# A change to a kernel

A Trainium2 kernel in raw Bass. Each change is traced through the code before it is run; then its result is given, and at the end why.

## The inputs

From the reference program:

~~~python
kernel_name = 'mk_adaln_d1_jaxref_r8_2b9be3'
~~~

The reference program's inputs, by name, type and shape:

~~~text
L0_attn_x: float32 [8, 512, 128]
L0_attn_Wq: float32 [128, 128]
L0_attn_bq: float32 [128]
L0_attn_Wk: float32 [128, 128]
L0_attn_bk: float32 [128]
L0_attn_Wv: float32 [128, 128]
L0_attn_bv: float32 [128]
L0_attn_Wp: float32 [128, 128]
L0_attn_bp: float32 [128]
L0_ffn_shared_gate: float32 [256, 128]
L0_ffn_shared_up: float32 [256, 128]
L0_ffn_shared_down: float32 [128, 256]
L0_ffn_gate_w: float32 [8, 128, 256]
L0_ffn_up_w: float32 [8, 128, 256]
L0_ffn_down_w: float32 [8, 256, 128]
L0_ffn_router_w: float32 [8, 128]
L0_ffn_routing_bias: float32 [8]
L0_c: float32 [8, 128]
L0_wmod: float32 [128, 768]
~~~

## The kernel

This version passes the check below. Parts that the changes do not touch are left out, as marked.

~~~python
from contextlib import ExitStack
import concourse.bass as bass
from concourse import mybir
ALU = mybir.AluOpType
ACT = mybir.ActivationFunctionType
AX_X = mybir.AxisListType.X
F32 = mybir.dt.float32
BF16 = mybir.dt.bfloat16
P = 128
B, T, C = 8, 512, 128
H = 16
DH = C // H
TT = T // P
HG = 4
# ... lines 15 to 19 left out
E, I = 8, 256
IC = I // P
# ... lines 22 to 28 left out
U32 = mybir.dt.uint32
I32 = mybir.dt.int32
TOKENS = B * T
K_TOP = 2
REC = C + 2
# ... lines 34 to 50 stand in the diff
    with ctx:
        def sb(name, shape, dt=F32):
            return ctx.enter_context(nc.sbuf_tensor(name, shape, dt))
# ... lines 54 to 57 left out
        st_bank = [psum(f"st{i}", [P, T]) for i in range(2)]
        mx_bank = [psum(f"mx{i}", [P, 2, T]) for i in range(2)]
        pv_bank = psum("pv", [P, T])
        misc = psum("misc", [P, T])
# ... lines 62 to 71 left out
        ident = sb("ident", [P, P])
# ... lines 73 to 99 left out
        h2T = sb("h2T", [P, B * T])
# ... lines 101 to 107 left out
        shared_w = sb("shared_w", [P, 4, P])
# ... lines 109 to 122 left out
        next_row = [sb(f"next_row{i}", [P, E]) for i in range(2)]
# ... lines 124 to 137 left out
        rec = [sb(f"rec{i}", [P, K_TOP, TT, REC]) for i in range(2)]
# ... lines 139 to 159 stand in the diff
        nat = x1_flat[:, 2 * DIRECT * T:2 * DIRECT * T + 6 * C].rearrange("p (j c) -> p j c", c=C)
        direct = [[x1_flat[:, (DIRECT * i + g) * T:(DIRECT * i + g + 1) * T] for g in range(DIRECT)] for i in range(2)]
        silu_s = pt[0][:, 0:IC, :]
# ... lines 163 to 180 stand in the diff
        routed_dram = nc.dram_tensor("routed", (E * REGION + P, REC), F32).ap()
        result_dram = nc.dram_tensor("results", (K_TOP * TOKENS, C), F32).ap()
# ... lines 183 to 216 left out
        rows_ready = sem("rows_ready")
# ... lines 218 to 221 left out
        routed_loaded = sem("routed_loaded")
# ... lines 223 to 225 left out
        misc_free = sem("misc_free")
# ... lines 227 to 242 left out
        s_silu = sem("s_silu")
        s_act = sem("s_act")
        s_down = sem("s_down")
        s_gated = sem("s_gated")
        s_out = sem("s_out")
        table_chain = sem("table_chain")
        early_ready = sem("early_ready")
        tables_ready = sem("tables_ready")
        padding_written = sem("padding_written")
        xu_loaded = [sem(f"xu_loaded{i}") for i in range(RING)]
        xuT_full = sem("xuT_full")
        xuT_ready = sem("xuT_ready")
        gu_full = sem("gu_full")
        silu_ready = sem("silu_ready")
        act_ready = sem("act_ready")
        w_ready = sem("w_ready")
        yu_full = sem("yu_full")
        yu_ready = sem("yu_ready")
        yu_sent = [sem(f"yu_sent{i}") for i in range(RING)]
        results_loaded = [sem(f"results_loaded{i}") for i in range(B)]
# ... lines 263 to 292 left out
            def plus(self, k):
                return Batch(self.const + k, self.it)
        def use(b, what):
            if b.const == -1:
                return BEFORE.index(what)
            if b.const == 0:
                return len(BEFORE) + FIRST.index(what)
            steady = len(BEFORE) + len(FIRST) + min(b.n - 1, B - 3) * len(STEADY)
            if b.const < B - 2:
                return steady + STEADY.index(what)
            if b.const == B - 2:
                return steady + NEXT_TO_LAST.index(what)
            return steady + len(NEXT_TO_LAST) + LAST.index(what)
# ... lines 306 to 310 left out
        AHEAD, B0, B1, B_LAST = Batch(-1), Batch(0), Batch(1), Batch(B - 1)
        def batches(body):
# ... lines 313 to 315 left out
            body(B_LAST, False, True)
        def wide(b, n):
            return b.const == B - 1 and n >= SLOTS // 2
        def score_bank(b, n, hh):
# ... lines 320 to 327 stand in the diff
        def direct_fill(f):
# ... lines 329 to 365 left out
        def load_ones(eng, i):
            eng.dma_start(ks[i][MROW:STACK].rearrange("p h (r c) -> p (h r) c", c=P),
                          ones_bf[MROW:STACK, :].unsqueeze(1).to_broadcast([M_PARTS, H * TT, P])).then_inc(key_ones[i], 16)
        def fill_values(eng, i):
            eng.memset(vs[i][:], 0.0).then_inc(v_cleared[i], 1)
            eng.wait_ge(v_cleared[i], 1)
            eng.memset(value_rows(i, 0)[:, :, :, DH], 1.0).then_inc(v_ready[i], 1)
            eng.memset(value_rows(i, 1)[:, :, :, DH], 1.0).then_inc(v_ready[i], 1)
        def hold(eng, sem_, value):
            eng.wait_ge(sem_, value)
            if eng.engine == nc.gpsimd.engine:
# ... lines 377 to 388 stand in the diff
            sp.dma_start(x_in[:], x[0].rearrange("(p t) c -> p t c", p=P)).then_inc(x_in_loaded, 16)
# ... lines 390 to 397 left out
            sp.dma_start(nat[:, 4:6, :], sh_down.rearrange("c (j i) -> c j i", j=IC)).then_inc(shared_loaded, 16)
# ... lines 399 to 493 left out
            sp.dma_start(weights[:, :, 0:I], gate_w.rearrange("e c i -> c e i")).then_inc(routed_loaded, 16)
            sp.dma_start(weights[:, :, I:2 * I], up_w.rearrange("e c i -> c e i")).then_inc(routed_loaded, 16)
            for j in range(IC):
# ... lines 497 to 524 stand in the diff
            sp.wait_ge(out_stored, 16 * B)
            sp.wait_ge(q_stored, all_stored(B_LAST, 0))
            sp.wait_ge(k_stored, all_stored(B_LAST, 1))
        @block.gpsimd
        def _(pool):
            pool.memset(ident[:], 0.0).then_inc(setup_pool, 1)
            pool.wait_ge(setup_pool, 1)
            pool.affine_select(out=ident[:], in_=ident[:], compare_op=ALU.not_equal, fill=1.0, base=0,
                               pattern=[[-1, P]], channel_multiplier=1).then_inc(consts_ready, 1)
# ... lines 534 to 545 left out
            pool.affine_select(out=earlier_token[:], in_=ones_bf[:], compare_op=ALU.is_gt, fill=0.0, base=0,
                               pattern=[[1, P]], channel_multiplier=-1).then_inc(consts_ready, 1)
# ... lines 548 to 553 left out
            for k in range(RING):
                pool.memset(digit[:, k:k + 1], float(E ** k)).then_inc(consts_ready, 1)
            pool.memset(pad_row[:], 0.0).then_inc(pad_ready, 1)
            pool.wait_ge(pad_ready, 1)
# ... lines 558 to 564 stand in the diff
            pool.iota(home[:], pattern=[[TOKENS, K_TOP], [1, TT]], base=0, channel_multiplier=TT,
                      allow_small_or_imprecise_dtypes=True).then_inc(setup_pool, 1)
            def residual(b):
                ga = mod_now[b.par][:, 0, :]
                pool.wait_ge(mod_loaded[b.par], 16 * (b.half + 1))
                pool.tensor_tensor(bp_ga[:], bp_bc[:], ga, ALU.mult).then_inc(bp_ga_ready, 1)
                pool.tensor_tensor(wp_ga[:], wT[:, 3, :], ga, ALU.mult).then_inc(wp_ga_ready, 1)
# ... lines 572 to 587 left out
            def scatter_rows(b, i):
                k, t = i // TT, i % TT
                pool.indirect_dma_start(out=routed_dram, out_offset=bass.IndirectOffsetOnAxis(ap=row_u[:, k, t:t + 1], axis=0),
                                        in_=rec[b.par][:, k, t, :], in_offset=None).then_inc(scattered, 16)
# ... lines 592 to 600 left out
            def scatter(b):
                hold(pool, rows_ready, b.n + 1)
                for i in range(K_TOP * TT):
                    scatter_rows(b, i)
# ... lines 605 to 629 left out
            scatter(B_LAST.plus(-1))
# ... lines 631 to 647 stand in the diff
            act.dma_start(router_nat[:], router_w).then_inc(c_loaded, 16)
# ... lines 649 to 654 left out
            act.activation(router_T[:], misc[:, B:B + E], ACT.Copy).then_inc(misc_free, 1)
# ... lines 656 to 659 left out
            def project_in(b, done):
                act.wait_ge(misc_full, done + 1)
                nb = b.n % B
                act.activation(hT[:], misc[:], ACT.Identity, bias=mod_T[:, 0, bass.ds(nb, 1)],
                               scale=mod_T[:, 1, bass.ds(nb, 1)]).then_inc(misc_free, 1)
# ... lines 665 to 757 left out
                        evacuate_qk(b.plus(2), 1, use(b, "k"))
# ... lines 759 to 798 stand in the diff
                for t in range(TT):
                    dve.bn_stats(st[:, t, :], src(t)).then_inc(chain, 1)
                for t in range(TT):
                    hold(dve, chain, TT * b.n + t + 1)
                    dve.bn_aggr(mv[:, t, :], st[:, t, :]).then_inc(ready, 1)
# ... lines 804 to 811 left out
            def clean_weights(i):
                pair, base = slice(i, i + 2), 5 * (i // 2)
# ... lines 814 to 829 left out
            def layer_norm2(b):
                normalise(x1_tile(b), mv2, rstd2, rstd2_ready, ln2, ln2_ready, b)
            def maxima(fills):
                for f in fills:
                    b, g, hh, half = fill_of(f)
# ... lines 835 to 880 left out
            def choose(b):
                step = 2 + 2 * TT
# ... lines 883 to 906 left out
            def gate_modulation(done):
# ... lines 908 to 911 left out
                dve.scalar_tensor_tensor(gate_rows, gate_rows, -1.0, gate_rows, ALU.mult, ALU.max).then_inc(gate_chain, 1)
# ... lines 913 to 915 left out
                dve.scalar_tensor_tensor(gate_rows, gate_sign, -1.0, gate_rows, ALU.add, ALU.mult).then_inc(gates_ready, 1)
            count = [0]
            def step(ins):
                count[0] += 1
# ... lines 920 to 977 stand in the diff
            clean_weights(2)
# ... lines 979 to 986 left out
            def body(b, first, last):
                for n in range(SLOTS):
# ... lines 989 to 1015 left out
                        add_router_bias(b.plus(-1), use(b, "lg"))
# ... lines 1017 to 1026 stand in the diff
                        assign_rows(b.plus(-1), use(b, "rank"))
            batches(body)
            def shared_act(b, j):
# ... lines 1030 to 1042 stand in the diff
            shared_act(0, 0)
            normalise_y(B_LAST, YG - 1, use(B_LAST, "y1_last"))
            shared_act(0, 1)
            shared_act(1, 0)
            residual_sum(B_LAST, use(B_LAST, "out_last"))
# ... lines 1048 to 1107 stand in the diff
                ins.then_inc(out_chain, 1)
                dve.wait_ge(out_chain, chained[0])
            def add_results(b):
                dve.wait_ge(results_loaded[b], 16 * K_TOP)
                linked(dve.tensor_tensor(results[b][0], results[b][0], results[b][1], ALU.add))
            def gate_and_add(b):
                r, xb = results[b][0], x1[:, TT * b:TT * (b + 1), :]
                linked(dve.tensor_tensor(r, r, gb_bc[:, b:b + 1, :].to_broadcast([P, TT, C]), ALU.mult))
                dve.tensor_tensor(xb, xb, r, ALU.add).then_inc(out_ready, 1)
            def finish_first(b):
                add_results(b)
                gate_and_add(b)
            def finish(b):
# ... lines 1121 to 1148 stand in the diff
            def transposes(src):
                for t in range(TT):
                    last = pe.transpose(misc[:, t * P:(t + 1) * P], src(t), ident[:])
                return last
            def free(done):
                pe.wait_ge(misc_free, done)
# ... lines 1155 to 1194 left out
            def h2_T(b, done):
                free(done)
                pe.wait_ge(h2_ready, K_TOP * b.n + 1)
                transposes(lambda t: rec[b.par][:, 0, t, 0:C]).then_inc(misc_full, 1)
            def router_logits(done):
                free(done)
                for t in range(TT):
                    last = pe.matmul(misc[:, t * E:(t + 1) * E], h2T_now[:, t * P:(t + 1) * P], router_T[:],
                                     start=True, stop=True)
                last.then_inc(misc_full, 1)
            def ranks(b, done):
                free(done)
                pe.wait_ge(marks_ready, b.n + 1)
                pe.matmul(misc[:, 0:(TT + 1) * E], earlier_token[:], marks[:].rearrange("p t e -> p (t e)"), start=True, stop=True)
                for t in range(TT):
                    last = pe.matmul(misc[:, (t + 1) * E:(TT + 1) * E], ones_bf[:],
                                     marks[:, t:t + 1, :].to_broadcast([P, TT - t, E]), start=False, stop=True,
                                     skip_group_check=True)
                last.then_inc(misc_full, 1)
# ... lines 1214 to 1336 left out
            def body(b, first, last):
                for n in range(SLOTS):
# ... lines 1339 to 1363 left out
                    if n == 15 and not first:
# ... lines 1365 to 1374 stand in the diff
                pe.wait_ge(s_act, IC * (b + 1))
                if b >= 2:
# ... lines 1377 to 1383 stand in the diff
            pe.wait_ge(exp_done, HG * SLOTS * B)
            shared_up(0, 0)
            y_T(B_LAST, YG - 1, use(B_LAST, "y1_last"))
            shared_up(0, 1)
            all_y_T(use(B_LAST, "yT_last"))
            shared_up(1, 0)
# ... lines 1390 to 1443 stand in the diff
        "L0_ffn_gate_w", "L0_ffn_up_w", "L0_ffn_down_w", "L0_ffn_router_w", "L0_ffn_routing_bias",
# ... lines 1445 to 1458 left out
~~~

## The check

Each version is built for the chip and then run in the instruction-level simulator with its race detector on. The run must end, and the outputs must be finite and agree with the reference within bounds. A version can fail by a data race, a semaphore race, a deadlock, NaN or inf, wrong values, a read of memory that it has not written, or a refusal by the build. The simulator fills memory that was never written with NaN and refuses most reads of bytes that still belong to an earlier tile.

## Change 1, to the kernel above

~~~diff
--- before.py
+++ after.py
@@ -34,17 +34,17 @@
 REGION = TOKENS + P
 DIRECT = 1
 DIRECT_FILLS = DIRECT * 2 * HG
-UNITS = K_TOP * TOKENS // P + E
 RING = 8
-MOST_UNITS = K_TOP * TOKENS // P + E - 1
 WRING = 6
-ARING = 4
+ARING = 3
 FAR = 1 << 20
-EARLY = 40
-LATE = UNITS - EARLY
-FIRST_SHARED = 2
-H2T_AT, LOGITS_AT, LIKELIEST_AT, CHOOSE_AT, RANK_AT, SCATTER_AT = 8, 10, 12, 14, 16, 16
-TABLES_AT = 18
+PAIR = 2 * P
+EARLY_PAIRS, LATE_PAIRS = 16, 12
+PAIRS = EARLY_PAIRS + LATE_PAIRS
+UNITS = PAIRS + K_TOP * TOKENS // P + E - 1 - 2 * PAIRS
+LAST_TABLE = (UNITS - PAIRS + RING - 1) // RING * RING + RING - LATE_PAIRS % RING
+TABLE = PAIRS + LAST_TABLE
+FIRST_SHARED = 3
 def adaln_block(nc: bass.Bass, x, Wq, bq, Wk, bk, Wv, bv, Wp, bp, sh_gate, sh_up, sh_down,
                 gate_w, up_w, down_w, router_w, routing_bias, c, wmod, out):
     ctx = ExitStack()
@@ -139,21 +139,22 @@
         x1 = sb("x1", [P, B * TT, C])
         pad_row = sb("pad_row", [P, REC])
         first_row = sb("first_row", [P, E])
-        unit_start = sb("unit_start", [P, UNITS])
+        unit_start = sb("unit_start", [P, 2 * EARLY_PAIRS])
         earlier = sb("earlier", [P, E, E])
         padded = sb("padded", [P, E])
         padded_i = sb("padded_i", [P, E], I32)
         region_end = sb("region_end", [P, E])
         skip = sb("skip", [P, E])
-        taken = sb("taken", [P, E])
-        entered = sb("entered", [P, UNITS, E])
-        skipped = sb("skipped", [P, UNITS, E])
-        unit_f = sb("unit_f", [P, 2, UNITS])
-        unit_row = sb("unit_row", [P, UNITS], I32)
+        taken = [sb(f"taken{i}", [P, E]) for i in range(2)]
+        blocks = sb("blocks", [P, E])
+        entered = sb("entered", [P, LAST_TABLE, E])
+        skipped = sb("skipped", [P, LAST_TABLE, E])
+        unit_f = sb("unit_f", [P, 2, TABLE])
+        unit_row = sb("unit_row", [P, TABLE], I32)
         digit = sb("digit", [P, RING])
-        digits = sb("digits", [P, UNITS // RING, RING])
-        packed_f = sb("packed_f", [P, UNITS // RING])
-        turn_experts = sb("turn_experts", [P, UNITS // RING], I32)
+        digits = sb("digits", [P, TABLE // RING, RING])
+        packed_f = sb("packed_f", [P, TABLE // RING])
+        turn_experts = sb("turn_experts", [P, TABLE // RING], I32)
         end_row = sb("end_row", [P, E], I32)
         bias_direct = sb("bias_direct", [P, DIRECT, 2])
         x1_flat = x1[:].rearrange("p r c -> p (r c)")
@@ -163,18 +164,18 @@
         act_s = pt[1][:].rearrange("p (b j) t -> p b j t", b=2)
         gated = pt[0][:, 2, :].rearrange("p (t c) -> p t c", t=TT)
         odd_q, odd_k = (b[1].rearrange("p h t -> p (h t)").bitcast(F32) for b in (qs, ks))
-        xu = [odd_k[:, i * REC:(i + 1) * REC] for i in range(RING)]
-        y_u = [odd_q[:, i * C:(i + 1) * C] for i in range(RING)]
-        w_u = [xu[i][:, C:C + 1] for i in range(RING)]
-        home_u = sb("home_u", [P, RING], U32)
+        xu = [odd_k[:, 2 * i * REC:2 * (i + 1) * REC].rearrange("p (h c) -> p h c", h=2) for i in range(RING)]
+        y_u = [odd_q[:, 2 * i * C:2 * (i + 1) * C].rearrange("p (h c) -> p h c", h=2) for i in range(RING)]
+        home_u = sb("home_u", [P, RING, 2], U32)
         unit_a = vs[0][:].rearrange("p t h d -> p (t h d)")
         unit_b = vs[1][:].rearrange("p t h d -> p (t h d)")
-        xuT = [unit_a[:, i * P:(i + 1) * P] for i in range(2)]
-        silu_u = [unit_a[:, 2 * P + i * I:2 * P + (i + 1) * I] for i in range(2)]
-        act_u = [unit_b[:, i * I:(i + 1) * I] for i in range(ARING)]
         flat_pt = [b[:].rearrange("p h t -> p (h t)") for b in pt]
-        w_unit = [b[:, o:o + 3 * I] for b, o in ((unit_a, 2 * P + 2 * I), (unit_b, ARING * I), (flat_pt[1], 0), (flat_pt[1], 3 * I),
+        wide_u = IC * PAIR
+        silu_u = [unit_a[:, i * wide_u:(i + 1) * wide_u] for i in range(2)]
+        act_u = [unit_b[:, 0:wide_u], unit_b[:, wide_u:2 * wide_u], flat_pt[1][:, 6 * I:6 * I + wide_u]]
+        w_unit = [b[:, o:o + 3 * I] for b, o in ((unit_a, 2 * wide_u), (unit_b, 2 * wide_u), (flat_pt[1], 0), (flat_pt[1], 3 * I),
                                                  (flat_pt[0], 0), (flat_pt[0], 3 * I))]
+        xuT = [b[:, 2 * wide_u + 3 * I:2 * wide_u + 3 * I + PAIR] for b in (unit_a, unit_b)]
         results = [[(odd_q, odd_k)[b // (B // 2)][:, (2 * (b % (B // 2)) + k) * T:(2 * (b % (B // 2)) + k + 1) * T]
                     .rearrange("p (t c) -> p t c", t=TT) for k in range(K_TOP)] for b in range(B)]
         q_dram = [nc.dram_tensor(f"q_parts{i}", (PARTS, DH, H, T), BF16).ap() for i in range(2)]
@@ -320,8 +321,25 @@
             if wide(b, n) and hh >= 2:
                 return mx_bank[1][:, hh % 2, :]
             return st_bank[hh % 2][:]
-        def y_bank(slot):
-            return (pv_bank[:], mx_bank[1][:, 1, :])[slot % 2][:, 0:C]
+        def halves(u):
+            return 2 if u < PAIRS else 1
+        def sends(slot, before):
+            return sum(halves(u) for u in range(slot, before, RING))
+        def xT_bank(u):
+            return pv_bank[:, u % 2 * PAIR:u % 2 * PAIR + halves(u) * P]
+        def up_bank(u, which):
+            return mx_bank[u % 2][:, which, 0:halves(u) * I]
+        def y_bank(u):
+            return st_bank[u % 2][:, 0:halves(u) * C].rearrange("p (h c) -> p h c", h=halves(u))
+        def shared_bank(b, j, which):
+            if b < FIRST_SHARED:
+                return mx_bank[j][:, which, :]
+            turn = (IC * (b - FIRST_SHARED) + j) % 3
+            if turn == 0:
+                return (pv_bank, misc)[which][:]
+            return mx_bank[2 - turn][:, which, :]
+        def down_bank(b):
+            return st_bank[(b + 1) % 2]
         def fill_of(f):
             b, g = f // (2 * HG * G), f // (2 * HG) % G
             return Batch(b), g, f // 2 % HG, f % 2
@@ -377,12 +395,7 @@
                 eng.sem_inc(pool_held, 1)
         result_v = result_dram.rearrange("(k b p t) c -> p k b t c", k=K_TOP, b=B, p=P)
         out_v = out.rearrange("b (p t) c -> p b t c", p=P)
-        OUT_ORDER = (2, 0, 3, 1, 4, 5, 6, 7)
-        def load_results(eng, half):
-            for slot in range(RING):
-                eng.wait_ge(yu_sent[slot], 16 * len(range(slot, MOST_UNITS, RING)))
-            for b in OUT_ORDER:
-                eng.dma_start(results[b][half], result_v[:, half, b]).then_inc(results_loaded[b], 16)
+        OUT_ORDER = (3, 0, 4, 1, 5, 2, 6, 7)
         block = ctx.enter_context(nc.Block())
         @block.sync
         def _(sp):
@@ -497,28 +510,38 @@
                 sp.dma_start(weights[:, :, 2 * I + j * C:2 * I + (j + 1) * C], down_w[:, j * P:(j + 1) * P, :].rearrange("e i c -> i e c")).then_inc(routed_loaded, 16)
             sp.wait_ge(pad_ready, 2)
             sp.dma_start(routed_dram[E * REGION:E * REGION + P, :], pad_row[:]).then_inc(padding_written, 16)
-            def load_unit(u, slot, wait):
-                row = sp.value_load(unit_row[0:1, bass.ds(u, 1)], min_val=0, max_val=E * REGION)
-                if wait:
+            def load_unit(u):
+                slot, rows = u % RING, halves(u) * P
+                row = sp.value_load(unit_row[0:1, bass.ds(u, 1)], min_val=0, max_val=E * REGION + P - rows)
+                if u >= RING:
                     sp.wait_ge(yu_ready, u - RING + 1)
-                sp.dma_start(xu[slot], routed_dram[bass.ds(row, P), :]).then_inc(xu_loaded[slot], 16)
-            def pad_regions():
+                sp.dma_start(xu[slot][:, 0:halves(u), :], routed_dram[bass.ds(row, rows), :].rearrange("(h p) c -> p h c", p=P)
+                             ).then_inc(xu_loaded[slot], 16)
+            def pad_regions(experts):
                 sp.wait_ge(tables_ready, 1)
-                for e in range(E):
+                for e in experts:
                     row = sp.value_load(end_row[0:1, e:e + 1], min_val=e * REGION, max_val=e * REGION + TOKENS)
                     sp.dma_start(routed_dram[bass.ds(row, P), :], pad_row[:]).then_inc(padding_written, 16)
             sp.wait_ge(early_ready, 1)
             sp.wait_ge(rows_free, 2 + B - 2)
             sp.wait_ge(st_full, HG * SLOTS * B)
-            for u in range(MOST_UNITS):
-                if u == EARLY - RING:
-                    pad_regions()
-                if u == EARLY:
+            for u in range(UNITS):
+                if u == 13:
+                    pad_regions(range(0, E // 2))
+                if u == 14:
+                    pad_regions(range(E // 2, E))
+                if u == EARLY_PAIRS:
                     sp.wait_ge(padding_written, 16 * (E + 1))
                     sp.wait_ge(scattered, BATCH_ROWS * B)
                     sp.wait_ge(tables_ready, 2)
-                load_unit(u, u % RING, u >= RING)
-            load_results(sp, 0)
+                if u == PAIRS:
+                    sp.wait_ge(tables_ready, 3)
+                load_unit(u)
+            for slot in range(RING):
+                sp.wait_ge(yu_sent[slot], 16 * sends(slot, UNITS))
+            for b in OUT_ORDER:
+                for k in range(K_TOP):
+                    sp.dma_start(results[b][k], result_v[:, k, b]).then_inc(results_loaded[b], 16)
             for place, b in enumerate(OUT_ORDER):
                 sp.wait_ge(out_ready, place + 1)
                 sp.dma_start(out_v[:, b], x1[:, TT * b:TT * (b + 1), :]).then_inc(out_stored, 16)
@@ -558,7 +581,7 @@
             pool.memset(pad_row[:, C + 1:C + 2], float(FAR)).then_inc(pad_ready, 1)
             pool.iota(first_row[:], pattern=[[REGION, E]], base=0, channel_multiplier=0,
                       allow_small_or_imprecise_dtypes=True).then_inc(consts_ready, 1)
-            pool.iota(unit_start[:], pattern=[[P, UNITS]], base=0, channel_multiplier=0,
+            pool.iota(unit_start[:], pattern=[[P, 2 * EARLY_PAIRS]], base=0, channel_multiplier=0,
                       allow_small_or_imprecise_dtypes=True).then_inc(consts_ready, 1)
             pool.affine_select(out=earlier[:], in_=ones_bf[:, 0:E * E].rearrange("p (e f) -> p e f", e=E), compare_op=ALU.is_gt,
                                fill=0.0, base=0, pattern=[[1, E], [-1, E]], channel_multiplier=0).then_inc(consts_ready, 1)
@@ -631,17 +654,17 @@
             rstd(mv2, ve2, var2_ready, rstd2, rstd2_ready, stats2_ready, B_LAST)
             rows_scattered(B_LAST.plus(-1))
             modulate2(B_LAST)
-            def send_unit(u, slot):
+            def send_unit(u):
+                slot = u % RING
                 hold(pool, yu_ready, u + 1)
-                pool.indirect_dma_start(out=result_dram, out_offset=bass.IndirectOffsetOnAxis(ap=home_u[:, slot:slot + 1], axis=0),
-                                        in_=y_u[slot], in_offset=None, bounds_check=K_TOP * TOKENS - 1,
-                                        oob_is_err=False).then_inc(yu_sent[slot], 16)
-            for u in range(MOST_UNITS):
-                if u == SCATTER_AT:
-                    hold(pool, rows_ready, B)
-                if SCATTER_AT <= u < SCATTER_AT + K_TOP * TT:
-                    scatter_rows(B_LAST, u - SCATTER_AT)
-                send_unit(u, u % RING)
+                for h in range(halves(u)):
+                    pool.indirect_dma_start(out=result_dram, out_offset=bass.IndirectOffsetOnAxis(ap=home_u[:, slot, h:h + 1], axis=0),
+                                            in_=y_u[slot][:, h, :], in_offset=None, bounds_check=K_TOP * TOKENS - 1,
+                                            oob_is_err=False).then_inc(yu_sent[slot], 16)
+            for u in range(UNITS):
+                if u == 4:
+                    scatter(B_LAST)
+                send_unit(u)
         @block.scalar
         def _(act):
             act.dma_start(c_nat[:], c).then_inc(c_loaded, 16)
@@ -759,40 +782,47 @@
             batches(body)
             def shared_silu(b, j):
                 act.wait_ge(s_full, IC * b + j + 1)
-                act.activation(silu_s[:, j, :], mx_bank[j][:, 0, :], ACT.Silu).then_inc(s_silu, 1)
+                if b > FIRST_SHARED:
+                    act.wait_ge(s_act, IC * (b - 1) + j + 1)
+                act.activation(silu_s[:, j, :], shared_bank(b, j, 0), ACT.Silu).then_inc(s_silu, 1)
             evacuate_y(B_LAST, YG - 1)
             shared_silu(0, 0)
             shared_silu(0, 1)
             evacuate_yT(use(B_LAST, "yT_last"))
             shared_silu(1, 0)
             shared_silu(1, 1)
-            def unit_xT(u, slot):
+            shared_silu(2, 0)
+            shared_silu(2, 1)
+            def unit_xT(u):
                 act.wait_ge(xuT_full, u + 1)
-                act.activation(xuT[slot % 2], mx_bank[0][:, slot % 2, 0:P], ACT.Copy).then_inc(xuT_ready, 1)
-            def unit_silu(u, slot):
+                act.activation(xuT[u % 2][:, 0:halves(u) * P], xT_bank(u), ACT.Copy).then_inc(xuT_ready, 1)
+            def unit_silu(u):
                 act.wait_ge(gu_full, u + 1)
-                act.activation(silu_u[slot % 2], st_bank[slot % 2][:, 0:I], ACT.Silu).then_inc(silu_ready, 1)
-            def unit_y(u, slot):
+                act.activation(silu_u[u % 2][:, 0:halves(u) * I], up_bank(u, 0), ACT.Silu).then_inc(silu_ready, 1)
+            def unit_y(u):
                 act.wait_ge(yu_full, u + 1)
-                act.activation(y_u[slot], y_bank(slot), ACT.Copy, scale=w_u[slot]).then_inc(yu_ready, 1)
+                for h in range(halves(u)):
+                    last = act.activation(y_u[u % RING][:, h, :], y_bank(u)[:, h, :], ACT.Copy, scale=xu[u % RING][:, h, C:C + 1])
+                last.then_inc(yu_ready, 1)
             for u in range(2):
-                unit_xT(u, u)
-            for i in range(MOST_UNITS + 2):
-                if i < MOST_UNITS:
-                    unit_silu(i, i % RING)
-                if i + 2 < MOST_UNITS:
-                    unit_xT(i + 2, (i + 2) % RING)
+                unit_xT(u)
+            for i in range(UNITS + 2):
+                if i < UNITS:
+                    unit_silu(i)
+                if i + 2 < UNITS:
+                    unit_xT(i + 2)
+                if i == UNITS + 1:
+                    shared_silu(FIRST_SHARED, 0)
                 if i >= 2:
-                    unit_y(i - 2, (i - 2) % RING)
-                if i == H2T_AT:
+                    unit_y(i - 2)
+                if i == 1:
                     evacuate_h2T(B_LAST, use(B_LAST, "h2T_last"))
-                if i == LOGITS_AT + 1:
+                if i == 3:
                     exp_minus_logits(B_LAST, use(B_LAST, "lg_last"))
-            for b in range(FIRST_SHARED, B):
+            shared_silu(FIRST_SHARED, 1)
+            for b in range(FIRST_SHARED + 1, B):
                 for j in range(IC):
                     shared_silu(b, j)
-                if b == FIRST_SHARED:
-                    load_results(act, 1)
         @block.vector
         def _(dve):
             def stats(src, st, mv, chain, ready, b):
@@ -920,58 +950,82 @@
                 ins.then_inc(table_chain, 1)
                 dve.wait_ge(table_chain, count[0])
             shift_p = P.bit_length() - 1
-            def region_starts():
-                step(dve.tensor_scalar(padded_i[:], padded_i[:], shift_p, shift_p, ALU.logical_shift_right, ALU.logical_shift_left))
-                step(dve.tensor_copy(padded[:], padded_i[:]))
+            def whole_blocks(dst, src, size, extra):
+                shift = size.bit_length() - 1
+                step(dve.tensor_scalar(padded_i[:], src, extra, None, ALU.add))
+                step(dve.tensor_scalar(padded_i[:], padded_i[:], shift, shift, ALU.logical_shift_right, ALU.logical_shift_left))
+                step(dve.tensor_copy(dst, padded_i[:]))
+            def starts():
                 step(dve.tensor_tensor(entered[:, 0:E, :], earlier[:], padded[:].unsqueeze(1).to_broadcast([P, E, E]), ALU.mult))
                 step(dve.tensor_reduce(region_end[:], entered[:, 0:E, :], AX_X, ALU.add))
-            def entered_units(units):
+            def take(rows, into):
+                step(dve.tensor_scalar(into[:], region_end[:], -1.0, float(rows), ALU.mult, ALU.add))
+                step(dve.tensor_scalar(into[:], into[:], 0.0, None, ALU.max))
+                step(dve.tensor_tensor(into[:], into[:], padded[:], ALU.min))
+            def skips(base):
                 step(dve.tensor_tensor(region_end[:], region_end[:], padded[:], ALU.add))
                 step(dve.tensor_scalar(skip[:], padded[:], -1.0, float(REGION), ALU.mult, ALU.add))
+                if base is not None:
+                    step(dve.tensor_tensor(skip[:, 0:E - 1], skip[:, 0:E - 1], base[:, 1:E], ALU.add))
+                    step(dve.tensor_tensor(skip[:, 0:E - 1], skip[:, 0:E - 1], base[:, 0:E - 1], ALU.subtract))
                 step(dve.memset(skip[:, E - 1:E], float(FAR)))
-                step(dve.tensor_tensor(entered[:, 0:units, :], unit_start[:, 0:units].unsqueeze(2).to_broadcast([P, units, E]),
+            def places(first, units, every):
+                begin = unit_start[:, 0:units * every:every]
+                step(dve.tensor_tensor(entered[:, 0:units, :], begin.unsqueeze(2).to_broadcast([P, units, E]),
                                        region_end[:].unsqueeze(1).to_broadcast([P, units, E]), ALU.is_ge))
-            def unit_places(units):
                 step(dve.tensor_tensor(skipped[:, 0:units, :], entered[:, 0:units, :],
                                        skip[:].unsqueeze(1).to_broadcast([P, units, E]), ALU.mult))
-                step(dve.tensor_reduce(unit_f[:, 0, 0:units], skipped[:, 0:units, :], AX_X, ALU.add))
-                step(dve.tensor_reduce(unit_f[:, 1, 0:units], entered[:, 0:units, 0:E - 1], AX_X, ALU.add))
-                step(dve.tensor_tensor(unit_f[:, 0, 0:units], unit_f[:, 0, 0:units], unit_start[:, 0:units], ALU.add))
+                step(dve.tensor_reduce(unit_f[:, 0, first:first + units], skipped[:, 0:units, :], AX_X, ALU.add))
+                step(dve.tensor_reduce(unit_f[:, 1, first:first + units], entered[:, 0:units, 0:E - 1], AX_X, ALU.add))
+                step(dve.tensor_tensor(unit_f[:, 0, first:first + units], unit_f[:, 0, first:first + units], begin, ALU.add))
+            def rows_from(first, units, base, ready):
+                dve.tensor_scalar(unit_row[:, first:first + units], unit_f[:, 0, first:first + units], base, float(E * REGION),
+                                  ALU.add, ALU.min).then_inc(ready, 1)
             def unit_experts(first, units, ready):
                 turns = slice(first // RING, (first + units) // RING)
-                step(dve.tensor_tensor(digits[:, turns, :], unit_f[:, 1, 0:units].rearrange("p (g k) -> p g k", k=RING),
+                step(dve.tensor_tensor(digits[:, turns, :], unit_f[:, 1, first:first + units].rearrange("p (g k) -> p g k", k=RING),
                                        digit[:].unsqueeze(1).to_broadcast([P, units // RING, RING]), ALU.mult))
                 step(dve.tensor_reduce(packed_f[:, turns], digits[:, turns, :], AX_X, ALU.add))
                 dve.tensor_copy(turn_experts[:, turns], packed_f[:, turns]).then_inc(ready, 1)
-            def early_regions():
-                dve.wait_ge(misc_free, use(B_LAST.plus(-1), "rank") + 1)
-                step(dve.tensor_tensor(padded[:], next_row[B % 2][:], first_row[:], ALU.subtract))
-                step(dve.tensor_scalar(padded_i[:], padded[:], 0.0, None, ALU.add))
-                region_starts()
-                step(dve.tensor_scalar(taken[:], region_end[:], -1.0, float(EARLY * P), ALU.mult, ALU.add))
-                step(dve.tensor_scalar(taken[:], taken[:], 0.0, None, ALU.max))
-                step(dve.tensor_tensor(taken[:], taken[:], padded[:], ALU.min))
-            def early_units():
-                entered_units(EARLY)
-                unit_places(EARLY)
-                dve.tensor_scalar(unit_row[:, 0:EARLY], unit_f[:, 0, 0:EARLY], float(E * REGION), None, ALU.min).then_inc(early_ready, 1)
-                unit_experts(0, EARLY, early_ready)
-            def late_regions():
+            def early_tables(part):
+                if part == 0:
+                    dve.wait_ge(misc_free, use(B_LAST.plus(-1), "rank") + 1)
+                    step(dve.tensor_tensor(padded[:], next_row[B % 2][:], first_row[:], ALU.subtract))
+                    whole_blocks(padded[:], padded[:], PAIR, 0.0)
+                if part == 1:
+                    starts()
+                    take(EARLY_PAIRS * PAIR, taken[0])
+                if part == 2:
+                    skips(None)
+                    places(0, EARLY_PAIRS, 2)
+                if part == 3:
+                    rows_from(0, EARLY_PAIRS, 0.0, early_ready)
+                    unit_experts(0, EARLY_PAIRS, early_ready)
+            def late_tables(part):
                 used = next_row[B % 2]
-                dve.wait_ge(misc_free, use(B_LAST, "rank_last") + 1)
-                dve.tensor_copy(end_row[:], used[:]).then_inc(tables_ready, 1)
-                step(dve.tensor_tensor(padded[:], used[:], first_row[:], ALU.subtract))
-                step(dve.tensor_tensor(padded[:], padded[:], taken[:], ALU.subtract))
-                step(dve.tensor_scalar(padded_i[:], padded[:], float(P - 1), None, ALU.add))
-                region_starts()
-            def late_entered():
-                entered_units(LATE)
-                step(dve.tensor_tensor(skip[:, 0:E - 1], skip[:, 0:E - 1], taken[:, 1:E], ALU.add))
-                step(dve.tensor_tensor(skip[:, 0:E - 1], skip[:, 0:E - 1], taken[:, 0:E - 1], ALU.subtract))
-            def late_rows():
-                unit_places(LATE)
-                dve.tensor_scalar(unit_row[:, EARLY:UNITS], unit_f[:, 0, 0:LATE], taken[:, 0:1], float(E * REGION),
-                                  ALU.add, ALU.min).then_inc(tables_ready, 1)
+                if part == 0:
+                    dve.wait_ge(misc_free, use(B_LAST, "rank_last") + 1)
+                    dve.tensor_copy(end_row[:], used[:]).then_inc(tables_ready, 1)
+                    step(dve.tensor_tensor(blocks[:], used[:], first_row[:], ALU.subtract))
+                    step(dve.tensor_tensor(blocks[:], blocks[:], taken[0][:], ALU.subtract))
+                    whole_blocks(blocks[:], blocks[:], P, float(P - 1))
+                    whole_blocks(padded[:], blocks[:], PAIR, 0.0)
+                if part == 1:
+                    starts()
+                    take(LATE_PAIRS * PAIR, taken[1])
+                    skips(taken[0])
+                if part == 2:
+                    places(EARLY_PAIRS, LATE_PAIRS, 2)
+                    rows_from(EARLY_PAIRS, LATE_PAIRS, taken[0][:, 0:1], tables_ready)
+                if part == 3:
+                    step(dve.tensor_tensor(padded[:], blocks[:], taken[1][:], ALU.subtract))
+                    step(dve.tensor_tensor(taken[0][:], taken[0][:], taken[1][:], ALU.add))
+                    starts()
+                    skips(taken[0])
+                if part == 4:
+                    places(PAIRS, LAST_TABLE, 1)
+                    rows_from(PAIRS, LAST_TABLE, taken[0][:, 0:1], tables_ready)
+                    unit_experts(EARLY_PAIRS, TABLE - EARLY_PAIRS, tables_ready)
             stats1(B0)
             layer_norm1(B0)
             clean_weights(0)
@@ -1017,10 +1071,8 @@
                     if n in (13, 14) and not first:
                         (likeliest, choose)[n - 13](b.plus(-1))
                     maxima(fills[1])
-                    if n == 9 and last:
-                        early_regions()
-                    if n == 10 and last:
-                        early_units()
+                    if n in (8, 9, 10, 12) and last:
+                        early_tables((8, 9, 10, 12).index(n))
                     if n == 12 and not last:
                         split_max(b.plus(1), 0, use(b, "m0"))
                     if n == 15 and not first:
@@ -1030,13 +1082,13 @@
                 dve.wait_ge(s_silu, IC * b + j + 1)
                 if b >= 2:
                     dve.wait_ge(s_down, b - 1)
-                dve.tensor_tensor(act_s[:, b % 2, j, :], silu_s[:, j, :], mx_bank[j][:, 1, :], ALU.mult).then_inc(s_act, 1)
+                dve.tensor_tensor(act_s[:, b % 2, j, :], silu_s[:, j, :], shared_bank(b, j, 1), ALU.mult).then_inc(s_act, 1)
             def shared_sum(b):
                 dve.wait_ge(s_down, b + 1)
                 dve.wait_ge(gb_loaded, 16)
-                if b == 1:
+                if b >= 1:
                     dve.wait_ge(s_out, b)
-                dve.tensor_tensor(gated, st_bank[b % 2][:].rearrange("p (t c) -> p t c", t=TT),
+                dve.tensor_tensor(gated, down_bank(b)[:].rearrange("p (t c) -> p t c", t=TT),
                                   gb_bc[:, b:b + 1, :].to_broadcast([P, TT, C]), ALU.mult).then_inc(s_gated, 1)
                 dve.wait_ge(s_gated, b + 1)
                 dve.tensor_tensor(x1[:, TT * b:TT * (b + 1), :], x1[:, TT * b:TT * (b + 1), :], gated, ALU.add).then_inc(s_out, 1)
@@ -1048,60 +1100,58 @@
             stats2(B_LAST)
             shared_act(1, 1)
             shared_sum(0)
-            def unit_rows(u, slot, turn, wait):
-                dve.wait_ge(xu_loaded[slot], 16 * (turn + 1))
-                if wait:
-                    dve.wait_ge(yu_sent[slot], 16 * turn)
-                dve.tensor_copy(home_u[:, slot:slot + 1], xu[slot][:, C + 1:C + 2])
-            def unit_act(u, slot):
+            shared_act(2, 0)
+            def unit_rows(u):
+                slot = u % RING
+                dve.wait_ge(xu_loaded[slot], 16 * (u // RING + 1))
+                if u >= RING:
+                    dve.wait_ge(yu_sent[slot], 16 * sends(slot, u))
+                dve.tensor_copy(home_u[:, slot, 0:halves(u)], xu[slot][:, 0:halves(u), C + 1])
+            def unit_act(u):
                 dve.wait_ge(silu_ready, u + 1)
-                dve.tensor_tensor(act_u[slot % ARING], silu_u[slot % 2], st_bank[slot % 2][:, I:2 * I], ALU.mult).then_inc(act_ready, 1)
+                dve.tensor_tensor(act_u[u % ARING][:, 0:halves(u) * I], silu_u[u % 2][:, 0:halves(u) * I], up_bank(u, 1),
+                                  ALU.mult).then_inc(act_ready, 1)
             def experts_of(turn):
                 return dve.value_load(turn_experts[0:1, bass.ds(turn, 1)], min_val=0, max_val=E ** RING - 1)
-            def unit_weights(u, slot, experts, wait):
+            def unit_weights(u, experts):
+                slot = u % RING
                 shift = E.bit_length() - 1
                 first = dve.snap(dve.to_reg(((experts >> (shift * slot)) & (E - 1)) * (3 * I)), min_val=0, max_val=(E - 1) * 3 * I)
-                if wait:
+                if u >= WRING:
                     dve.wait_ge(yu_full, u - WRING + 1)
                 dve.tensor_copy(w_unit[u % WRING], weights.rearrange("p e i -> p (e i)")[:, bass.ds(first, 3 * I)]).then_inc(w_ready, 1)
             dve.wait_ge(routed_loaded, 64)
             dve.wait_ge(early_ready, 2)
-            experts = [experts_of(0)]
+            experts = experts_of(0)
             for u in range(2):
-                unit_weights(u, u, experts[0], False)
+                unit_weights(u, experts)
+            shared_act(2, 1)
             shared_sum(1)
+            layer_norm2(B_LAST)
             for u in range(2):
-                unit_rows(u, u, 0, False)
-            dve.wait_ge(s_down, FIRST_SHARED)
-            for i in range(MOST_UNITS):
+                unit_rows(u)
+            shared_sum(2)
+            for i in range(UNITS):
                 ahead = i + 2
-                if ahead < MOST_UNITS:
-                    if ahead == EARLY:
-                        dve.wait_ge(tables_ready, 3)
+                if ahead < UNITS:
+                    if ahead == EARLY_PAIRS:
+                        dve.wait_ge(tables_ready, 4)
                     if ahead % RING == 0:
-                        experts = [experts_of(ahead // RING)]
-                    unit_weights(ahead, ahead % RING, experts[0], ahead >= WRING)
-                unit_act(i, i % RING)
-                if ahead < MOST_UNITS:
-                    unit_rows(ahead, ahead % RING, ahead // RING, ahead >= RING)
-                if i == 0:
-                    layer_norm2(B_LAST)
-                if i == LOGITS_AT:
+                        experts = experts_of(ahead // RING)
+                    unit_weights(ahead, experts)
+                unit_act(i)
+                if ahead < UNITS:
+                    unit_rows(ahead)
+                if i == 2:
                     add_router_bias(B_LAST, use(B_LAST, "lg_last"))
-                if i == LIKELIEST_AT:
+                if i == 3:
                     likeliest(B_LAST)
-                if i == CHOOSE_AT:
+                if i == 4:
                     choose(B_LAST)
-                if i == RANK_AT:
+                if i == 6:
                     assign_rows(B_LAST, use(B_LAST, "rank_last"))
-                if i == TABLES_AT:
-                    late_regions()
-                if i == TABLES_AT + 2:
-                    late_entered()
-                if i == TABLES_AT + 4:
-                    late_rows()
-                if i == TABLES_AT + 6:
-                    unit_experts(EARLY, LATE, tables_ready)
+                if i in (7, 8, 9, 10, 11):
+                    late_tables(i - 7)
             chained = [0]
             def linked(ins):
                 chained[0] += 1
@@ -1121,28 +1171,26 @@
                 r = results[b][0]
                 add_results(b)
                 dve.wait_ge(s_down, b + 1)
-                dve.tensor_tensor(r, st_bank[b % 2][:].rearrange("p (t c) -> p t c", t=TT), r, ALU.add).then_inc(s_gated, 1)
+                dve.tensor_tensor(r, down_bank(b)[:].rearrange("p (t c) -> p t c", t=TT), r, ALU.add).then_inc(s_gated, 1)
                 dve.wait_ge(s_gated, b + 1)
                 gate_and_add(b)
-            shared_act(2, 0)
-            shared_act(2, 1)
-            shared_act(3, 0)
-            finish(2)
-            shared_act(3, 1)
-            shared_act(4, 0)
+            for j in range(IC):
+                shared_act(3, j)
+            for j in range(IC):
+                shared_act(4, j)
+            finish(3)
+            for j in range(IC):
+                shared_act(5, j)
             finish_first(0)
-            finish(3)
-            shared_act(4, 1)
-            shared_act(5, 0)
+            finish(4)
+            for j in range(IC):
+                shared_act(6, j)
             finish_first(1)
-            finish(4)
-            shared_act(5, 1)
-            shared_act(6, 0)
             finish(5)
-            shared_act(6, 1)
-            shared_act(7, 0)
+            for j in range(IC):
+                shared_act(7, j)
+            finish_first(2)
             finish(6)
-            shared_act(7, 1)
             finish(7)
         @block.tensor
         def _(pe):
@@ -1365,10 +1413,12 @@
                         ranks(b.plus(-1), use(b, "rank"))
             batches(body)
             def shared_up(b, j):
-                if b >= 1:
+                if 1 <= b < FIRST_SHARED:
                     pe.wait_ge(s_act, IC * (b - 1) + j + 1)
+                if b > FIRST_SHARED + 1 or b == FIRST_SHARED + 1 and j == 1:
+                    pe.wait_ge(s_act, IC * b + j - 2)
                 for which in range(2):
-                    last = pe.matmul(mx_bank[j][:, which, :], shared_w[:, IC * which + j, :], h2T[:, T * b:T * (b + 1)],
+                    last = pe.matmul(shared_bank(b, j, which), shared_w[:, IC * which + j, :], h2T[:, T * b:T * (b + 1)],
                                      start=True, stop=True)
                 last.then_inc(s_full, 1)
             def shared_dn(b):
@@ -1377,7 +1427,7 @@
                     pe.wait_ge(s_gated, b - 1)
                 for t in range(TT):
                     for j in range(IC):
-                        last = pe.matmul(st_bank[b % 2][:, t * P:(t + 1) * P], act_s[:, b % 2, j, t * P:(t + 1) * P],
+                        last = pe.matmul(down_bank(b)[:, t * P:(t + 1) * P], act_s[:, b % 2, j, t * P:(t + 1) * P],
                                          shared_down[:, j, :], start=(j == 0), stop=(j == IC - 1))
                 last.then_inc(s_down, 1)
             products(B_LAST, SLOTS - 1)
@@ -1390,54 +1440,66 @@
             project_out(B_LAST, use(B_LAST, "out_last"))
             shared_up(1, 1)
             shared_dn(0)
-            def unit_T(u, slot, turn):
-                pe.wait_ge(xu_loaded[slot], 16 * (turn + 1))
-                pe.transpose(mx_bank[0][:, slot % 2, 0:P], xu[slot][:, 0:C], ident[:]).then_inc(xuT_full, 1)
-            def unit_up(u, slot, wait):
+            def unit_T(u):
+                slot = u % RING
+                pe.wait_ge(xu_loaded[slot], 16 * (u // RING + 1))
+                for h in range(halves(u)):
+                    last = pe.transpose(xT_bank(u)[:, h * P:(h + 1) * P], xu[slot][:, h, 0:C], ident[:])
+                last.then_inc(xuT_full, 1)
+            def unit_up(u):
                 pe.wait_ge(xuT_ready, u + 1)
-                if wait:
+                if u >= 2:
                     pe.wait_ge(act_ready, u - 1)
                 else:
                     pe.wait_ge(w_ready, u + 1)
+                rows = halves(u) * P
                 for m in range(2 * IC):
-                    last = pe.matmul(st_bank[slot % 2][:, m * P:(m + 1) * P], w_unit[u % WRING][:, m * P:(m + 1) * P], xuT[slot % 2],
-                                     start=True, stop=True)
+                    last = pe.matmul(up_bank(u, m // IC)[:, m % IC * rows:(m % IC + 1) * rows], w_unit[u % WRING][:, m * P:(m + 1) * P],
+                                     xuT[u % 2][:, 0:rows], start=True, stop=True)
                 last.then_inc(gu_full, 1)
-            def unit_dn(u, slot, wait):
+            def unit_dn(u):
                 pe.wait_ge(act_ready, u + 1)
-                if wait:
+                if u >= 2:
                     pe.wait_ge(yu_ready, u - 1)
+                else:
+                    pe.wait_ge(s_gated, FIRST_SHARED - 1 + u)
+                for h in range(halves(u)):
+                    for j in range(IC):
+                        first = (j * halves(u) + h) * P
+                        last = pe.matmul(y_bank(u)[:, h, :], act_u[u % ARING][:, first:first + P],
+                                         w_unit[u % WRING][:, 2 * I + j * C:2 * I + (j + 1) * C], start=(j == 0), stop=(j == IC - 1))
+                last.then_inc(yu_full, 1)
+            shared_up(2, 0)
+            shared_up(2, 1)
+            shared_dn(1)
+            for u in range(2):
+                unit_T(u)
+            shared_dn(2)
+            pe.wait_ge(routed_loaded, 64)
+            for i in range(UNITS + 2):
+                if i < UNITS:
+                    unit_up(i)
+                if i + 2 < UNITS:
+                    unit_T(i + 2)
+                if i == UNITS + 1:
+                    pe.wait_ge(misc_free, use(B_LAST, "rank_last") + 1)
+                    shared_up(FIRST_SHARED, 0)
+                if i >= 2:
+                    unit_dn(i - 2)
+                if i == 1:
+                    h2_T(B_LAST, use(B_LAST, "h2T_last"))
+                if i == 2:
+                    router_logits(use(B_LAST, "lg_last"))
+                if i == 6:
+                    ranks(B_LAST, use(B_LAST, "rank_last"))
+            shared_up(FIRST_SHARED, 1)
+            for j in range(IC):
+                shared_up(FIRST_SHARED + 1, j)
+            shared_dn(FIRST_SHARED)
+            for b in range(FIRST_SHARED + 2, B):
                 for j in range(IC):
-                    last = pe.matmul(y_bank(slot), act_u[slot % ARING][:, j * P:(j + 1) * P],
-                                     w_unit[u % WRING][:, 2 * I + j * C:2 * I + (j + 1) * C], start=(j == 0), stop=(j == IC - 1))
-                last.then_inc(yu_full, 1)
-            pe.wait_ge(s_act, IC * (FIRST_SHARED - 1) + 1)
-            for u in range(2):
-                unit_T(u, u, 0)
-            shared_dn(1)
-            pe.wait_ge(routed_loaded, 64)
-            for i in range(MOST_UNITS + 2):
-                if i < 2:
-                    pe.wait_ge(s_gated, FIRST_SHARED - 1 + i)
-                if i < MOST_UNITS:
-                    unit_up(i, i % RING, i >= 2)
-                if i + 2 < MOST_UNITS:
-                    unit_T(i + 2, (i + 2) % RING, (i + 2) // RING)
-                if i >= 2:
-                    unit_dn(i - 2, (i - 2) % RING, i >= 4)
-                if i == H2T_AT:
-                    h2_T(B_LAST, use(B_LAST, "h2T_last"))
-                if i == LOGITS_AT:
-                    router_logits(use(B_LAST, "lg_last"))
-                if i == RANK_AT:
-                    ranks(B_LAST, use(B_LAST, "rank_last"))
-            shared_up(2, 0)
-            pe.wait_ge(yu_ready, MOST_UNITS)
-            shared_up(2, 1)
-            for b in range(FIRST_SHARED + 1, B):
-                shared_up(b, 0)
+                    shared_up(b, j)
                 shared_dn(b - 1)
-                shared_up(b, 1)
             shared_dn(B - 1)
 _INS = ["L0_attn_x", "L0_attn_Wq", "L0_attn_bq", "L0_attn_Wk", "L0_attn_bk", "L0_attn_Wv", "L0_attn_bv",
         "L0_attn_Wp", "L0_attn_bp", "L0_ffn_shared_gate", "L0_ffn_shared_up", "L0_ffn_shared_down",
~~~

### Trace

1. Hunks, in order.
- Constants: `PAIR`=256, `PAIRS`=28, `UNITS`=28+64+7-56=43, `LAST_TABLE`=(15+7)//8*8+8-4=20, `TABLE`=48, `ARING`=3, `FIRST_SHARED`=3.
- Table tiles are resized; `taken` becomes two tiles; `blocks` is new.
- `xu`, `y_u`, `home_u` hold two halves; `silu_u`, `act_u`, `w_unit`, `xuT` are re-laid over `vs` and `pt`.
- Bank helpers: `xT_bank` in `pv_bank`, `up_bank` in `mx_bank[u % 2]`, `y_bank` in `st_bank[u % 2]`, `shared_bank`, `down_bank`.
- `load_results` is removed; `OUT_ORDER` changes.
- SP: paired loads, padding at u=13 and 14, all result loads.
- Pool: shorter iota, paired sends, `scatter(B_LAST)` at u=4.
- ScalarE, VectorE, TensorE: new tables, unit loops, shared-expert order.

2. Counts and shapes. `places(0, 16, 2)` reads `unit_start[0:32:2]`, the late call `[0:24:2]`, the last `[0:20]`, all inside 32. `entered` holds 20 rows, which covers 16, 12, 20 and E=8. `unit_experts(16, 32)` fills turns 2 to 5 of 6; u=42 reads turn 5. Blocks number at most 64+7=71, 56 go in pairs, and 15 singles remain, matching u=28 to 42. `xu` needs 8×260=2080 floats; `results` already slices `odd_k` to 4096. `xuT` ends at 1024+768+256=2048 elements of `vs`, against 1792 before; the shape of `vs` is left out. `act_u[2]` ends at 1536+512=2048, which is HG×T if `pt` has that shape, also left out. `tables_ready` gets four increments (late parts 0, 2, 4, 4), matching SP's waits 1, 2, 3 and VectorE's 4.

3. Does `pv_bank` see two engines at once? `xT_bank(u)` is `pv_bank[:, u % 2 * PAIR: ...]`. `pv_bank` is `[P, T]`, 512 floats, one 2 KiB bank. Both parities therefore share one bank, columns 0–255 and 256–511. The old lines used `mx_bank[0][:, slot % 2, 0:P]`, and index `slot % 2` chose between two separate banks of that `[P, 2, T]` tensor.
TensorE prologue: `for u in range(2): unit_T(u)`. `unit_T(0)` waits `xu_loaded[0]` ≥16, transposes into columns 0–255, then increments `xuT_full` to 1. `unit_T(1)` waits only `xu_loaded[1]` ≥16 and transposes into columns 256–511.
ScalarE prologue: `unit_xT(0)` waits `xuT_full` ≥1 and reads columns 0–255 on all 128 partitions.
No printed line orders the transposes of `unit_T(1)` against that ScalarE read. `unit_T` has no wait on `xuT_ready`, and the first such wait is in `unit_up(0)`, which comes afterwards.

4. The steady state of the same bank. In trip i TensorE runs `unit_up(i)`, with `pe.wait_ge(xuT_ready, u + 1)`, then `unit_T(i + 2)`. At i=0 the wait `xuT_ready` ≥1 means `unit_xT(0)` is done, so columns 0–255 may be overwritten by unit 2. `unit_xT(1)`, reading columns 256–511, is not covered by that wait. At i=20 the wait is ≥21, and unit 22 is written while the read of unit 21 is uncovered. At i=40 unit 42 writes columns 0–127 against the read of unit 41 in columns 256–383. Does another TensorE wait cover it? `act_ready` ≥ i−1 in `unit_up(i)` implies `unit_silu(i-2)`, which ScalarE issues before `unit_xT(i)`, and `unit_xT(i+1)` comes later still. `yu_ready` ≥ i−3 in `unit_dn(i-2)` comes after `unit_T(i+2)` in program order. The bytes are disjoint, the bank and quadrants are the same. The Trainium skill, "PSUM — Partial Sum Buffer", states that a TensorE write and a ScalarE read in one bank and quadrant collide even at disjoint columns, and that PSUM must be guarded by bank, not address. This is an unordered bank conflict in the prologue and on every trip that issues a transpose.

5. `mx_bank` hand-over from shared expert 2 to the units. `unit_up(0)` writes both banks of `mx_bank[0]` after `w_ready` ≥1. VectorE issues `shared_act(2, 0)` before `unit_weights(0)`, but `shared_dn(2)` is the firmer cover: it waits `s_act` ≥ `IC * (b + 1)`=6 ahead of the loop, so both `shared_act(2, j)` and their silus are complete. In steady state `unit_up(u)` waits `act_ready` ≥ u−1, which is `unit_act(u-2)` and, through `silu_ready`, `unit_silu(u-2)`. ScalarE reads `which`=0 and VectorE `which`=1, separate banks. Those waits close it.

6. `st_bank`. `down_bank(1)`=`st_bank[0]`, `down_bank(2)`=`st_bank[1]`. `unit_dn(0)` waits `s_gated` ≥2, the read by `shared_sum(1)`; `unit_dn(1)` waits ≥3, `shared_sum(2)`. Later units wait `yu_ready` ≥ u−1. In the tail `shared_dn(3)` writes `st_bank[0]`, which `unit_y(42)` reads. It waits `s_act` ≥8, which needs `shared_silu(3, 1)`, issued on ScalarE after `unit_y(42)`. Queue order on ScalarE plus a later completion thus orders `unit_y(42)` before that write.

7. Aliases in `pt`. `act_u[2]` occupies `flat_pt[1][1536:2048]`, the same bytes as `act_s[:, 1, 1]`. `shared_dn(1)` reads them; `unit_act(2)` writes them after VectorE's `shared_sum(1)` waited `s_down` ≥2. `w_unit[2]` is `flat_pt[1][0:768]`, which `shared_dn(2)` reads as `act_s[:, 0]`; `unit_weights(2)` follows `shared_sum(2)` and its wait `s_down` ≥3. `w_unit[4]` covers `silu_s`; `shared_silu(3, 0)` writes there after `s_full` ≥7, which TensorE raises at i=44 after `unit_dn(41)`. Units 40 and 41 use slots 4 and 5, unit 42 slot 0, so the write is ordered. `unit_act(u)` reuses `act_u[u % 3]` after `unit_dn(u-3)`: `gu_full` ≥ u+1 follows `unit_dn(u-3)`, issued in trip u−1, and matmuls complete in program order.

8. Deadlock check around the early trips. Pool holds `rows_ready` ≥8 at u=4, which needs `assign_rows` at VectorE trip 6. VectorE's first wait on `yu_sent` is `unit_rows(8)` in trip 6, slot 0, `sends(0, 8)`=2, value 32, sent before u=4. `assign_rows` needs `ranks` at TensorE trip 6, after `unit_T(8)`; SP loads unit 8 after `yu_ready` ≥1. SP at u=13 waits `tables_ready` ≥1 from trip 7, which needs units up to 9. At u=16 it waits ≥2 from trip 9. VectorE's wait ≥4 falls in trip 14, after part 4 in trip 11. No cycle appears. `tables_ready` increments all come from VectorE with chained waits between most of them.

9. Tail banks. `shared_bank` turns for (3,0), (3,1), (4,0), (4,1) are 0, 1, 2, 0. `shared_up(4, 1)` waits `s_act` ≥7, the read of (3,0). `shared_up(3, 0)` writes `pv_bank` after `unit_up(42)` saw `xuT_ready` ≥43, and `misc` after its `misc_free` wait. `shared_up(3, 1)` and `(4, 0)` follow `unit_dn(42)`, which waited `act_ready` ≥43. `OUT_ORDER` matches the finish order 3, 0, 4, 1, 5, 2, 6, 7.

10. Weighing. Steps 5 to 9 close or rest on omitted shapes. The fault of steps 3 and 4 is a missing order on every schedule, first met when `unit_T(1)` writes `pv_bank` against `unit_xT(0)`, then on about 41 further trips. A table error giving wrong values would only show later. The doubt is whether the detector counts disjoint bytes of one bank; the check names PSUM bank conflicts as races. The forecast is a data race on `pv_bank`.

Verdict before the run: it fails with a data race (chance of passing: 22 in 100).

### Result

The version failed with a data race.

~~~text
PsumBankConflict: PSUM bank conflict (core 0): Activation READ(pv) and the earlier PE WRITE(pv) both use PSUM bank 6, partitions 0-31, and nothing orders them: the earlier instruction is PE instruction #1926 and engine Activation is only synchronized with PE instructions through #1924.
Prior Instruction I-9542 :  PE Matmult out=[dt.float32@pv_set+384:[[512, 128], [1, 128]]] in=[dt.float32@ident_set:[[128, 128], [1, 128]], dt.float32@ks1_set+390:[[4096, 128], [1, 128]]] start_tensor_calc=True stop_tensor_calc=True is_transpose=True tile_size=(128, 128) tile_position=(0, 0)  update:S[xuT_full]++1
Current Instruction I-3590 : ACT Activation wait:S[xuT_full]>=1 out=[dt.float32@vs0_set+1792:[[2048, 128], [1, 256]]] in=[dt.float32@pv_set:[[512, 128], [1, 256]], 0, 1, 0] func=ActivationFunctionType.Copy  update:S[xuT_ready]++1
~~~

## Trying a fix

Steps 3 and 4 found this fault. The Activation `READ(pv)` of 256 columns is `unit_xT(0)`, which waits only `xuT_full` >= 1. The PE write at `pv_set+384` is the second half of `unit_T(1)`. PE needs a wait for the previous unit's read, since every other bank is occupied.

~~~diff
--- before.py
+++ after.py
@@ -1444,4 +1444,6 @@
                 slot = u % RING
                 pe.wait_ge(xu_loaded[slot], 16 * (u // RING + 1))
+                if u >= 1:
+                    pe.wait_ge(xuT_ready, u)
                 for h in range(halves(u)):
                     last = pe.transpose(xT_bank(u)[:, h * P:(h + 1) * P], xu[slot][:, h, 0:C], ident[:])
~~~

`unit_T(u)` now starts after `unit_xT(u - 1)` has left `pv_bank`, in the prologue and in every trip. No cycle appears: in trip i it needs `unit_xT(i + 1)`, which ScalarE issues after `unit_silu(i - 1)` and `unit_y(i - 4)`, both fed by earlier TensorE trips. The next increment of `xuT_ready` follows this wait, so no semaphore race arises. The remaining risk is a later fault in the tables, the aliases over left-out shapes or the tail, hidden by the early stop. Chance of passing: 80 in 100.

The patched version passed the check.

The pass confirms that the wait in `unit_T` removes the reported conflict and that no hidden second fault fails this check; the patched version was not run on a chip. It cures the fault and keeps the paired units. It gives up overlapping a unit's transposes with the previous unit's copy. The cause's "every other bank is occupied" is too wide: `misc` lies idle between the B_LAST `ranks` evacuation and `shared_up(3, 0)`.

## Why change 1 failed

The deciding rule comes from the Trainium skill, "PSUM — Partial Sum Buffer": a TensorE write and a ScalarE read in one bank and quadrant collide even at disjoint columns.

The earlier kernel's `unit_T` had no `xuT_ready` wait either. There `mx_bank[0][:, slot % 2, 0:P]` gave each parity its own bank, and `pe.wait_ge(xuT_ready, u + 1)` in `unit_up` covered the reuse two units later.

A chip would be harmed whenever the two overlap: that page reports a collision error and mostly wrong reads (not run).

The trace in hindsight. Step 3 decided it, naming the reported pair. The 41 further trips that step 10 counts from step 4 (i=0 to 40) recount correctly; the message shows only the prologue pair, the rest not run.

A false detail in step 7: "`w_unit[4]` covers `silu_s`". It spans 0:768 of 0:1024; 768:1024 lies in `w_unit[5]`. The ordering argued there still holds.

Step 2 rested on left-out shapes. The message gives rows of 2048 for `vs0_set` and 4096 for `ks1_set`; the `pt` slices stand in the patched version. Step 10's doubt is settled: disjoint columns of one bank count. Its remark that the check names PSUM bank conflicts as races is false: the printed check lists data races without mentioning banks, and only the message shows that a bank conflict is reported as one. No second fault was named; step 6's order stands unchanged in the patched version, which settles only the simulator.

To carry over. When a change moves a PSUM double buffer, compute whether its two slots still fall in different 2 KiB banks. If they share a bank and quadrant, each TensorE write must be ordered against the other engine's read of the other slot too, by a wait of its own or by one that already implies it.
